# A change to a kernel

A Trainium2 kernel in Tile for eight cores. Each change is traced through the code before it is run; then its result is given, and at the end why.

## The inputs

From the reference program:

~~~python
kernel_name = 'mk_adaln_d1_jaxref_r4_ba4b26'
~~~

The reference program's inputs, by name, type and shape, before any split over the cores:

~~~text
L0_attn_inputs: bfloat16 [8, 1024, 256]
L0_attn_w_in: bfloat16 [768, 256]
L0_attn_w_out: bfloat16 [256, 256]
L0_attn_b_out: bfloat16 [256]
L0_ffn_W_r: bfloat16 [256, 256]
L0_ffn_W_k: bfloat16 [256, 256]
L0_ffn_W_v: bfloat16 [256, 256]
L0_ffn_mu_r: bfloat16 [256]
L0_ffn_mu_k: bfloat16 [256]
L0_c: bfloat16 [8, 256]
L0_wmod: bfloat16 [256, 1536]
~~~

## The kernel

This version passes the check below.

~~~python
import concourse.bass as bass
import concourse.tile as tile
from concourse import mybir
from concourse.libnrt import ArmIdentity, get_dma_mask_from_physical, logical_to_physical_core_id
BF = mybir.dt.bfloat16
F32 = mybir.dt.float32
ALU = mybir.AluOpType
ACT = mybir.ActivationFunctionType
AX = ("core_a", "core_b", "hbm")
NB = 8
H, HD = 16, 16
EPS = 1e-5
def input_shard_spec():
    return {"L0_attn_inputs": (AX, None, None), "L0_c": (AX, None)}
def _target(arm):
    base = arm.logical - arm.logical % 8
    phys = logical_to_physical_core_id(base)
    return phys, ArmIdentity(phys, n=128).pa
def kernel(tc, ins, outs):
    nc = tc.nc
    x_d, w_in_d, w_out_d, b_out_d = (ins[k] for k in ("L0_attn_inputs", "L0_attn_w_in", "L0_attn_w_out", "L0_attn_b_out"))
    wr_d, wk_d, wv_d = ins["L0_ffn_W_r"], ins["L0_ffn_W_k"], ins["L0_ffn_W_v"]
    mur_d, muk_d, c_d, wmod_d = ins["L0_ffn_mu_r"], ins["L0_ffn_mu_k"], ins["L0_c"], ins["L0_wmod"]
    out_d = outs[0]
    RING = 2
    DVE_RATE, PE_RATE = 0.9, 0.32
    ACCS = 1
    LAG = 4
    import contextlib
    with contextlib.ExitStack() as st:
        cst = st.enter_context(tc.sbuf_pool(name="cst", bufs=1))
        wk = st.enter_context(tc.sbuf_pool(name="wk", bufs=5))
        pp = st.enter_context(tc.sbuf_pool(name="pp", bufs=LAG + 4))
        ps_s = st.enter_context(tc.psum_pool(name="ps_s", bufs=RING))
        ps_a = st.enter_context(tc.psum_pool(name="ps_a", bufs=ACCS))
        ps_m = st.enter_context(tc.psum_pool(name="ps_m", bufs=8 - ACCS - 2 * RING))
        st.enter_context(tc.manual_schedule())
        xs = cst.tile([128, NB, 256], BF, name="xs")
        xv = x_d[0, :, :].rearrange("(b p) d -> p b d", p=128)
        win = cst.tile([128, 6, 256], BF, name="win")
        wiv = w_in_d[:, :].rearrange("(k p) d -> p k d", p=128)
        wmod = cst.tile([128, 2, 1536], BF, name="wmod")
        wmv = wmod_d[:, :].rearrange("(k p) e -> p k e", p=128)
        ccol = cst.tile([128, 2], BF, name="ccol")
        bcol = cst.tile([128, 2], BF, name="bcol")
        mur = cst.tile([128, 2], BF, name="mur")
        muk = cst.tile([128, 2], BF, name="muk")
        wout = cst.tile([128, 2, 256], BF, name="wout")
        wr = cst.tile([128, 2, 256], BF, name="wr")
        wkk = cst.tile([128, 2, 256], BF, name="wkk")
        wv = cst.tile([128, 2, 256], BF, name="wv")
        nc.sync.dma_start(out=xs[:, 0:2, :], in_=xv[:, 0:2, :])
        nc.scalar.dma_start(out=ccol[:], in_=c_d[0, :].rearrange("(k p) -> p k", p=128))
        nc.sync.dma_start(out=win[:, 0:2, :], in_=wiv[:, 0:2, :])
        nc.sync.dma_start(out=wmod[:, :, 0:512], in_=wmv[:, :, 0:512])
        nc.sync.dma_start(out=win[:, 2:4, :], in_=wiv[:, 2:4, :])
        nc.sync.dma_start(out=win[:, 4:6, :], in_=wiv[:, 4:6, :])
        nc.sync.dma_start(out=xs[:, 2:4, :], in_=xv[:, 2:4, :])
        nc.sync.dma_start(out=wmod[:, :, 512:1536], in_=wmv[:, :, 512:1536])
        for t, d in ((bcol, b_out_d), (mur, mur_d), (muk, muk_d)):
            nc.sync.dma_start(out=t[:], in_=d[:].rearrange("(k p) -> p k", p=128))
        for t, d in ((wout, w_out_d), (wr, wr_d), (wkk, wk_d), (wv, wv_d)):
            nc.sync.dma_start(out=t[:], in_=d[:, :].rearrange("(k p) d -> p k d", p=128))
        nc.sync.dma_start(out=xs[:, 4:8, :], in_=xv[:, 4:8, :])
        onesb = cst.tile([128, 512], BF, name="onesb")
        nc.vector.memset(onesb[:], 1.0)
        ident = cst.tile([128, 128], BF, name="ident")
        nc.gpsimd.affine_select(out=ident[:], in_=onesb[:, 0:128], compare_op=ALU.is_equal, fill=0.0, base=0,
                                pattern=[[-1, 128]], channel_multiplier=1)
        neghalf = cst.tile([128, 4], F32, name="neghalf")
        nc.gpsimd.memset(neghalf[:], -0.5)
        hm8 = cst.tile([128, 8], F32, name="hm8")
        nc.gpsimd.memset(hm8[:], 0.25)
        nc.gpsimd.affine_select(out=hm8[:], in_=hm8[:], compare_op=ALU.is_ge, fill=0.0, base=0,
                                pattern=[[-16, 8]], channel_multiplier=1)
        nc.gpsimd.affine_select(out=hm8[:], in_=hm8[:], compare_op=ALU.is_ge, fill=0.0, base=15,
                                pattern=[[16, 8]], channel_multiplier=-1)
        hm = cst.tile([128, 4], F32, name="hm")
        nc.vector.tensor_tensor(out=hm[:], in0=hm8[:, 0:4], in1=hm8[:, 4:8], op=ALU.add)
        KT = cst.tile([128, 2, 1024], BF, name="KT")
        QM = cst.tile([128, NB, 2, 4, 128], BF, name="QM")
        V = cst.tile([128, NB, H, HD + 1], BF, name="V")
        h2T = cst.tile([128, 2, 1026], BF, name="h2T")
        xb = cst.tile([128, NB, 256], BF, name="xb")
        y = cst.tile([128, NB, 256], BF, name="y")
        rec = cst.tile([128, NB, H], F32, name="rec")
        recv = cst.tile([128, 8, NB, 256], BF, name="recv")
        flag = cst.tile([1, 16], F32, name="flag")
        flags = cst.tile([1, 8, 16], F32, name="flags")
        flagi = cst.tile([1, 1], mybir.dt.int32, name="flagi")
        def warm(out, n):
            nc.tensor.matmul(out, lhsT=onesb[:, 0:128], rhs=onesb[:, 0:n], start=True, stop=True, skip_group_check=True)
        wu = ps_s.tile([128, 512], F32, name="wu", tag="S")
        for _ in range(6):
            warm(wu[:], 512)
        sil = cst.tile([128, 2, 2], BF, name="sil")
        def mod_col(out, m):
            for k in range(2):
                nc.tensor.matmul(out, lhsT=wmod[:, k, m * 128:(m + 1) * 128], rhs=sil[:, k, :], start=(k == 0), stop=(k == 1))
        modT = cst.tile([128, 12], F32, name="modT")
        winT = cst.tile([128, 2, 768], BF, name="winT")
        def ln_stats(src, name):
            st6 = wk.tile([128, 6], F32, name=name + "st", tag=name + "st")
            nc.vector.bn_stats(out=st6[:], in_=src)
            mv = wk.tile([128, 2], F32, name=name + "mv", tag=name + "mv")
            nc.vector.bn_aggr(out=mv[:], in_=st6[:])
            ve = wk.tile([128, 1], F32, name=name + "ve", tag=name + "ve")
            nc.vector.tensor_scalar(out=ve[:], in0=mv[:, 1:2], scalar1=EPS, scalar2=None, op0=ALU.add)
            yield
            rs = wk.tile([128, 1], F32, name=name + "rs", tag=name + "rs")
            nc.gpsimd.tensor_tensor(out=rs[:], in0=ve[:], in1=neghalf[:, 0:1], op=ALU.pow)
            yield mv[:, 0:1], rs[:]
        mv1 = cst.tile([128, NB, 2], F32, name="mv1")
        ve1 = cst.tile([128, NB], F32, name="ve1")
        rs1 = cst.tile([128, NB], F32, name="rs1")
        def ln1_moments(i):
            st6 = wk.tile([128, 6], F32, name="l1st", tag="l1st")
            nc.vector.bn_stats(out=st6[:], in_=xs[:, i, :])
            nc.vector.bn_aggr(out=mv1[:, i, :], in_=st6[:])
        def ln1_rstd(lo, hi):
            nc.vector.tensor_scalar(out=ve1[:, lo:hi], in0=mv1[:, lo:hi, 1], scalar1=EPS, scalar2=None, op0=ALU.add)
            nc.gpsimd.tensor_tensor(out=rs1[:, lo:hi], in0=ve1[:, lo:hi], in1=neghalf[:, 0:hi - lo], op=ALU.pow)
        def ln_apply(src, mv, rs, name):
            xn = wk.tile([128, 256], BF, name=name + "xn", tag=name + "xn")
            nc.vector.tensor_scalar(out=xn[:], in0=src, scalar1=mv, scalar2=rs, op0=ALU.subtract, op1=ALU.mult)
            return xn
        def to_T(xn, dst, sc, bi, name, act=False):
            pts = [ps_m.tile([128, 2, 128], BF, name=name, tag="m") for _ in range(2 if act else 1)] * (1 if act else 2)
            for k in range(2):
                nc.tensor.transpose(pts[k][:, k, :], xn[:, k * 128:(k + 1) * 128], ident[:])
            for k in range(2):
                if act and k == 0:
                    nc.scalar.activation(out=dst(k), in_=pts[k][:, k, :], func=ACT.Identity, scale=sc[:, k:k + 1], bias=bi[:, k:k + 1])
                else:
                    nc.vector.tensor_scalar(out=dst(k), in0=pts[k][:, k, :], scalar1=sc[:, k:k + 1], scalar2=bi[:, k:k + 1],
                                            op0=ALU.mult, op1=ALU.add)
        hmx = cst.tile([128, 4, 128], BF, name="hmx")
        def mask_q(i, q):
            nc.vector.tensor_tensor(out=QM[:, i], in0=q.unsqueeze(2).to_broadcast([128, 2, 4, 128]),
                                    in1=hmx[:].unsqueeze(1).to_broadcast([128, 2, 4, 128]), op=ALU.mult)
        def prep(b, early=False):
            xn = []
            for i in (b, b + 1):
                xn.append(ln_apply(xs[:, i, :], mv1[:, i, 0:1], rs1[:, i:i + 1], "l1"))
                if i == b:
                    yield 0, 0.26, 0
            yield 0, 0.64, 0.26
            hT = wk.tile([128, 2, 2, 128], BF, name="hT", tag="hT")
            pts = [ps_m.tile([128, 2, 2, 128], BF, name="phT", tag="m") for _ in range(2 if early else 1)] * (1 if early else 2)
            for k in range(2):
                for i in range(2):
                    nc.tensor.transpose(pts[k][:, k, i, :], xn[i][:, k * 128:(k + 1) * 128], ident[:])
            for k in range(2):
                sc, bi = modT[:, 2 + k:3 + k], modT[:, k:k + 1]
                if early and k == 0:
                    nc.scalar.activation(out=hT[:, k], in_=pts[k][:, k], func=ACT.Identity, scale=sc, bias=bi)
                else:
                    nc.vector.tensor_scalar(out=hT[:, k], in0=pts[k][:, k], scalar1=sc, scalar2=bi, op0=ALU.mult, op1=ALU.add)
            if early:
                yield
            else:
                yield 0, 0, 0.26
            tok = slice(b * 128, (b + 2) * 128)
            qk = []
            for s in range(2):
                pk = ps_m.tile([128, 2, 256], F32, name="pqk", tag="m")
                qk.append(pk)
                for g in range(2):
                    if not early and s + g:
                        yield 0, 0.6 * g, 0.26
                    for k in range(2):
                        nc.tensor.matmul(pk[:, g, :], lhsT=winT[:, k, s * 256 + g * 128:s * 256 + (g + 1) * 128],
                                         rhs=hT[:, k].rearrange("p b q -> p (b q)"), start=(k == 0), stop=(k == 1))
                if s == 0 and early:
                    qT = wk.tile([128, 2, 256], BF, name="qT", tag="qT")
                    nc.scalar.activation(out=qT[:], in_=pk[:], func=ACT.Copy)
                elif s == 0:
                    qT = wk.tile([128, 2, 256], BF, name="qT", tag="qT")
                    nc.vector.tensor_copy(out=qT[:], in_=pk[:])
                    if b == 2:
                        mask_q(2, qT[:, :, 0:128])
                elif early:
                    nc.scalar.activation(out=KT[:, :, tok], in_=pk[:], func=ACT.Copy)
                else:
                    nc.vector.tensor_copy(out=KT[:, :, tok], in_=pk[:])
            q4 = qT[:].rearrange("p g (b q) -> p b g q", b=2)
            if early:
                for i in range(2):
                    mask_q(i, q4[:, i])
                    if i == 0:
                        yield
            elif b == 2:
                yield
                mask_q(3, q4[:, 1])
            else:
                for e in range(4):
                    if e % 2 == 0:
                        yield 0, 0.53, 0
                    nc.vector.tensor_scalar(out=QM[:, b:b + 2, :, e, :], in0=q4, scalar1=hm[:, e:e + 1], scalar2=None, op0=ALU.mult)
                done.add(f"q{b}")
            yield 0, 0, 0.26
            pv = ps_m.tile([128, 2, 256], F32, name="pv", tag="m")
            for i in range(2):
                for k in range(2):
                    nc.tensor.matmul(pv[:, i, :], lhsT=hT[:, k, i, :], rhs=winT[:, k, 512:768], start=(k == 0), stop=(k == 1))
                if i == 0 and not early:
                    yield 0, 0.6, 0.26
            if b < 4:
                yield
            nc.vector.tensor_copy(out=V[:, b:b + 2, :, 0:HD], in_=pv[:].rearrange("p b (h d) -> p b h d", h=H))
        def ln1_late():
            for i in (6, 7):
                ln1_moments(i)
                yield 0, 0.45, 0
            ln1_rstd(6, NB)
            yield 3, 0, 0
        W = {}
        gates = cst.tile([128, 4], F32, name="gates")
        mus = cst.tile([128, 8], F32, name="mus")
        bbc = cst.tile([128, 256], BF, name="bbc")
        def weights2():
            pm = ps_m.tile([128, 8, 2], F32, name="pmod", tag="m")
            for m in range(4, 12):
                mod_col(pm[:, m - 4], m)
                if m == 7:
                    yield 0, 0.07, 0.2
            nc.vector.tensor_reduce(out=modT[:, 4:12], in_=pm[:], op=ALU.add, axis=mybir.AxisListType.X)
            yield 0, 0.85, 0
            nc.vector.tensor_scalar(out=modT[:, 8:10], in0=modT[:, 8:10], scalar1=1.0, scalar2=None, op0=ALU.add)
            sgs, abs_ = [], []
            for o, m, f in ((0, 4, 1.0), (2, 10, 0.5)):
                sg = cst.tile([128, 2], F32, name=f"sg{o}")
                nc.vector.tensor_scalar(out=sg[:], in0=modT[:, m:m + 2], scalar1=0.0, scalar2=2.0 * f, op0=ALU.is_ge, op1=ALU.mult)
                ab = cst.tile([128, 2], F32, name=f"ab{o}")
                nc.vector.tensor_scalar(out=ab[:], in0=modT[:, m:m + 2], scalar1=-1.0, scalar2=0.25, op0=ALU.mult, op1=ALU.max)
                sgs.append(sg), abs_.append(ab)
            for o, m, f in ((0, 4, 1.0), (2, 10, 0.5)):
                nc.vector.tensor_tensor(out=abs_[o // 2][:], in0=modT[:, m:m + 2], in1=abs_[o // 2][:], op=ALU.max)
            for o, m in ((0, mur), (4, muk)):
                nc.vector.tensor_copy(out=mus[:, o:o + 2], in_=m[:])
                nc.vector.tensor_scalar(out=mus[:, o + 2:o + 4], in0=m[:], scalar1=-1.0, scalar2=1.0, op0=ALU.mult, op1=ALU.add)
            for o, m, f in ((0, 4, 1.0), (2, 10, 0.5)):
                nc.vector.scalar_tensor_tensor(out=gates[:, o:o + 2], in0=sgs[o // 2][:], scalar=-f, in1=abs_[o // 2][:], op0=ALU.add, op1=ALU.mult)
            yield 0, 0.45, 0
            bg = cst.tile([128, 2], F32, name="bg")
            nc.vector.tensor_tensor(out=bg[:], in0=bcol[:], in1=gates[:, 0:2], op=ALU.mult)
            bls = []
            for k in range(2):
                bl = cst.tile([128, 128], BF, name=f"bl{k}")
                nc.vector.tensor_scalar(out=bl[:], in0=onesb[:, 0:128], scalar1=bg[:, k:k + 1], scalar2=None, op0=ALU.mult)
                bls.append(bl)
            yield 0, 0.33, 0.13
            pb = ps_m.tile([128, 256], F32, name="pb", tag="m")
            for k in range(2):
                nc.tensor.matmul(pb[:, k * 128:(k + 1) * 128], lhsT=bls[k][:], rhs=ident[:], start=True, stop=True)
            nc.vector.tensor_copy(out=bbc[:], in_=pb[:])
            yield 0, 0.4, 0
            def tr(src, name):
                pt = ps_m.tile([128, 2, 256], BF, name=name, tag="m")
                for k in range(2):
                    for e in range(2):
                        nc.tensor.transpose(pt[:, k, e * 128:(e + 1) * 128], src[:, e, k * 128:(k + 1) * 128], ident[:])
                return pt
            for src, o, name in ((wout, 0, "woT"), (wv, 2, "wvT")):
                g = cst.tile([128, 2, 256], BF, name=name + "g")
                for e in range(2):
                    nc.vector.tensor_scalar(out=g[:, e, :], in0=src[:, e, :], scalar1=gates[:, o + e:o + e + 1], scalar2=None, op0=ALU.mult)
                yield 0, 0.33, 0.26
                pt = tr(g, name + "p")
                t = cst.tile([128, 2, 256], BF, name=name)
                nc.vector.tensor_copy(out=t[:], in_=pt[:])
                W[name] = t
                yield 0, 0.4, 0
            for src, name in ((wkk, "wkT"), (wr, "wrT")):
                pt = tr(src, name + "p")
                W[name] = cst.tile([128, 2, 256], BF, name=name)
                nc.vector.tensor_copy(out=W[name][:], in_=pt[:])
                yield 0, 0.33, 0.26
            for o, name in ((4, "wkT"), (0, "wrT")):
                W[name + "s"] = [cst.tile([128, 2, 256], BF, name=f"{name}{q}") for q in range(2)]
        def weights3():
            for o, name in ((4, "wkT"), (0, "wrT")):
                for q in range(2):
                    for k in range(2):
                        nc.gpsimd.tensor_scalar(out=W[name + "s"][q][:, k, :], in0=W[name][:, k, :], scalar1=mus[:, o + 2 * q + k:o + 2 * q + k + 1], scalar2=None, op0=ALU.mult)
                        yield 1, 0, 0, 0.89
        A = {}
        def normalise(i, acc, h0=0, h1=H):
            if i not in A:
                A[i] = cst.tile([128, H, HD], BF, name=f"A{i}")
            nc.vector.reciprocal(out=rec[:, i, h0:h1], in_=acc[:, :, HD])
            nc.vector.tensor_tensor(out=A[i][:, h0:h1], in0=acc[:, :, 0:HD], in1=rec[:, i, h0:h1].unsqueeze(2).to_broadcast([128, h1 - h0, HD]), op=ALU.mult)
        def next_xb(i):
            for b in ([0, 1] if i == 0 else [i + 1] if i + 1 < NB else []):
                nc.gpsimd.tensor_tensor(out=xb[:, b, :], in0=xs[:, b, :], in1=bbc[:], op=ALU.add)
                t_pool[0] += 0.62
        def post(i):
            pt = ps_m.tile([128, 2, 128], BF, name="paT", tag="m")
            Af = A[i][:].rearrange("p h d -> p (h d)")
            for k in range(2):
                nc.tensor.transpose(pt[:, k, :], Af[:, k * 128:(k + 1) * 128], ident[:])
            aT = wk.tile([128, 2, 128], BF, name="aT", tag="aT")
            if act_free[0]:
                nc.scalar.activation(out=aT[:], in_=pt[:], func=ACT.Copy)
            else:
                nc.vector.tensor_copy(out=aT[:], in_=pt[:])
            next_xb(i)
            yield 0, 1.2, 0.26
            po = ps_m.tile([128, 256], F32, name="po", tag="m")
            for k in range(2):
                nc.tensor.matmul(po[:], lhsT=aT[:, k, :], rhs=W["woT"][:, k, :], start=(k == 0), stop=(k == 1))
            x1 = wk.tile([128, 256], BF, name="x1", tag="x1")
            nc.vector.tensor_tensor(out=x1[:], in0=po[:], in1=xb[:, i, :], op=ALU.add)
            ln = ln_stats(x1[:], "l2")
            next(ln)
            yield 0, 0, 0, 0.55
            stats = next(ln)
            yield 0, 0.26, 0
            xn = ln_apply(x1[:], *stats, "l2")
            by_pe = "v" in done and t_dve[0] > t_pe[0] + 2.0
            by_pool = t_pool[0] < t_dve[0] + 0.5 and i < 6
            yield 0, 0.5 if by_pe or by_pool else 0.83, 0.13
            o = 2 + i * 128
            to_T(xn, lambda k: h2T[:, k, o:o + 128], modT[:, 8:10], modT[:, 6:8], "ph2T", act=act_free[0])
            now, prev = h2T[:, :, o:o + 128], h2T[:, :, o - 1:o + 127]
            kr = wk.tile([128, 2, 128], BF, name="kr", tag="kr")
            k2 = wk.tile([128, 2, 128], BF, name="k2", tag="k2")
            if by_pe:
                wks, wrs, hk, hr = W["wkTs"], W["wrTs"], (now, prev), (now, prev)
            else:
                d = wk.tile([128, 2, 128], BF, name="d", tag="d")
                if by_pool:
                    yield 0, 0, 0, 0.62
                (nc.gpsimd if by_pool else nc.vector).tensor_tensor(out=d[:], in0=now, in1=prev, op=ALU.subtract)
                yield 0, 1.05, 0
                xk = wk.tile([128, 2, 128], BF, name="xk", tag="xk")
                xr = wk.tile([128, 2, 128], BF, name="xr", tag="xr")
                for t, c in ((xk, 4), (xr, 0)):
                    for k in range(2):
                        nc.vector.scalar_tensor_tensor(out=t[:, k, :], in0=d[:, k, :], scalar=mus[:, c + k:c + k + 1], in1=prev[:, k, :], op0=ALU.mult, op1=ALU.add)
                wks, wrs, hk, hr = [W["wkT"]], [W["wrT"]], [xk], [xr]
            yield (0, 0, 0.26) if by_pe else (0, 0.67, 0.26)
            pk = ps_m.tile([128, 2, 128], F32, name="pfk", tag="m")
            last = 2 * len(hk) - 1
            for e in range(2):
                if e and by_pe:
                    yield 0, 0.67, 0.26
                for n, (q, k) in enumerate([(q, k) for q in range(len(hk)) for k in range(2)]):
                    nc.tensor.matmul(pk[:, e, :], lhsT=wks[q][:, k, e * 128:(e + 1) * 128], rhs=hk[q][:, k, :], start=(n == 0), stop=(n == last))
            if act_free[0]:
                nc.scalar.activation(out=kr[:], in_=pk[:], func=ACT.Relu)
                nc.scalar.activation(out=k2[:], in_=kr[:], func=ACT.Square)
            else:
                nc.vector.tensor_scalar(out=kr[:], in0=pk[:], scalar1=0.0, scalar2=None, op0=ALU.max)
                nc.vector.tensor_tensor(out=k2[:], in0=kr[:], in1=kr[:], op=ALU.mult)
            pr = ps_m.tile([128, 256], F32, name="pfr", tag="m")
            for q in range(len(hr)):
                yield 0, 0, 0.26, 0, int(q == len(hr) - 1)
                for k in range(2):
                    nc.tensor.matmul(pr[:], lhsT=hr[q][:, k, :], rhs=wrs[q][:, k, :], start=(q + k == 0), stop=(2 * q + k == last))
            t = wk.tile([128, 256], BF, name="t", tag="t")
            nc.scalar.activation(out=t[:], in_=pr[:], func=ACT.Tanh, scale=0.5)
            by_pool = t_pool[0] < t_dve[0] + 0.5 and i < 6
            yield 0, 0.34 if by_pool else 0.67, 0.26
            pv = ps_m.tile([128, 256], F32, name="pfv", tag="m")
            for e in range(2):
                nc.tensor.matmul(pv[:], lhsT=k2[:, e, :], rhs=W["wvT"][:, e, :], start=(e == 0), stop=(e == 1))
            u = wk.tile([128, 256], BF, name="u", tag="u")
            nc.vector.scalar_tensor_tensor(out=u[:], in0=t[:], scalar=1.0, in1=pv[:], op0=ALU.add, op1=ALU.mult)
            if by_pool:
                yield 0, 0, 0, 0.62
            (nc.gpsimd if by_pool else nc.vector).tensor_tensor(out=y[:, i, :], in0=x1[:], in1=u[:], op=ALU.add)
        t_dve, t_pool, t_pe, done, act_free = [0], [0], [0], set(), [False]
        aT7 = cst.tile([128, 2, 128], BF, name="aT7")
        def turn7(k):
            pt = ps_m.tile([128, 128], BF, name="paT", tag="m")
            nc.tensor.transpose(pt[:], A[NB - 1][:].rearrange("p h d -> p (h d)")[:, k * 128:(k + 1) * 128], ident[:])
            nc.vector.tensor_copy(out=aT7[:, k, :], in_=pt[:])
        def last_post(tell, rest, wu):
            i, o = NB - 1, 2 + (NB - 1) * 128
            def hot(*ns):
                for n in ns:
                    warm(wu[:, 0:n], n)
            rest(1)
            turn7(1)
            rest(1)
            next(tell)
            po = ps_m.tile([128, 256], F32, name="po", tag="m")
            for k in range(2):
                nc.tensor.matmul(po[:], lhsT=aT7[:, k, :], rhs=W["woT"][:, k, :], start=(k == 0), stop=(k == 1))
            x1 = wk.tile([128, 256], BF, name="x1", tag="x1")
            nc.vector.tensor_tensor(out=x1[:], in0=po[:], in1=xb[:, i, :], op=ALU.add)
            ln = ln_stats(x1[:], "l2")
            next(ln)
            stats = next(ln)
            next(tell, None)
            hot(512, 512)
            rest(3)
            xn = ln_apply(x1[:], *stats, "l2")
            hot(512, 512)
            to_T(xn, lambda k: h2T[:, k, o:o + 128], modT[:, 8:10], modT[:, 6:8], "ph2T", act=True)
            rest(9)
            hot(512)
            pks = [ps_m.tile([128, 128], F32, name="pfk", tag="m") for _ in range(2)]
            kr = wk.tile([128, 2, 128], BF, name="kr", tag="kr")
            k2 = wk.tile([128, 2, 128], BF, name="k2", tag="k2")
            for e in range(2):
                for n, (k, q) in enumerate(((0, 0), (0, 1), (1, 0), (1, 1)) if e else ((1, 0), (1, 1), (0, 0), (0, 1))):
                    nc.tensor.matmul(pks[e][:], lhsT=W["wkTs"][q][:, k, e * 128:(e + 1) * 128], rhs=h2T[:, k, o - q:o - q + 128], start=(n == 0), stop=(n == 3))
            nc.vector.tensor_scalar(out=kr[:, 0, :], in0=pks[0][:], scalar1=0.0, scalar2=None, op0=ALU.max)
            nc.scalar.activation(out=kr[:, 1, :], in_=pks[1][:], func=ACT.Relu)
            for e in range(2):
                nc.vector.tensor_tensor(out=k2[:, e, :], in0=kr[:, e, :], in1=kr[:, e, :], op=ALU.mult)
            pr = ps_m.tile([128, 256], F32, name="pfr", tag="m")
            n = 0
            for q in range(2):
                for k in range(2):
                    nc.tensor.matmul(pr[:], lhsT=h2T[:, k, o - q:o - q + 128], rhs=W["wrTs"][q][:, k, :], start=(n == 0), stop=(n == 3))
                    n += 1
            t = wk.tile([128, 256], BF, name="t", tag="t")
            nc.scalar.activation(out=t[:], in_=pr[:], func=ACT.Tanh, scale=0.5)
            pv = ps_m.tile([128, 256], F32, name="pfv", tag="m")
            for e in range(2):
                nc.tensor.matmul(pv[:], lhsT=k2[:, e, :], rhs=W["wvT"][:, e, :], start=(e == 0), stop=(e == 1))
            u = wk.tile([128, 256], BF, name="u", tag="u")
            nc.vector.scalar_tensor_tensor(out=u[:], in0=t[:], scalar=1.0, in1=pv[:], op0=ALU.add, op1=ALU.mult)
            nc.vector.tensor_tensor(out=y[:, i, :], in0=x1[:], in1=u[:], op=ALU.add)
        ov = out_d[:, :, :].rearrange("r (b p) d -> p r b d", p=128)
        with tc.collective(replica_groups=[list(range(8))], shared_outs=[recv[:], flags[:]], sems=NB + 1) as cc:
            def send(i, cc=cc):
                for arm in tc.SwitchCoreId([mybir.EngineType.Pool, mybir.EngineType.SP], n=128):
                    phys, pa = _target(arm)
                    r = arm.logical % 8
                    if r:
                        cc.remote_dma(recv[:, r, i, :], y[:, i, :], remote_sem=cc.sems[i], pid=pa.pnc, routing_id=pa.rid,
                                      dma_engine_mask=get_dma_mask_from_physical(int(arm), phys))
                    else:
                        if i == 0:
                            cc.wait_entry_barrier(synchronizes=[recv[:]])
                        tot = 0
                        for q in range(int(arm) // 8 * 8, int(arm) // 8 * 8 + 8):
                            if q != int(arm):
                                tot += bin(get_dma_mask_from_physical(q, int(arm))).count("1")
                        cc.wait_inc(cc.sems[i], tot, acquire=[recv[:, 1:8, i, :]])
                        nc.sync.dma_start(out=ov[:, 0, i, :], in_=y[:, i, :])
                        nc.sync.dma_start(out=ov[:, 1:8, i, :], in_=recv[:, 1:8, i, :])
            ext = cst.tile([128, 4], F32, name="ext")
            def extremes(part):
                r = rec[:, 0:NB - 1, :] if part == 0 else rec[:, NB - 1, :]
                r = r.rearrange("p b h -> p (b h)") if part == 0 else r
                nc.vector.tensor_reduce(out=ext[:, part:part + 1], in_=r, op=ALU.max, axis=mybir.AxisListType.X)
                nc.vector.tensor_reduce(out=ext[:, 2 + part:3 + part], in_=r, op=ALU.min, axis=mybir.AxisListType.X)
            def tell():
                extremes(1)
                low = wk.tile([128, 2], F32, name="low", tag="low")
                nc.vector.tensor_scalar(out=low[:], in0=ext[:, 2:4], scalar1=1e-25, scalar2=None, op0=ALU.is_lt)
                bad = wk.tile([128, 2], BF, name="bad", tag="bad")
                nc.vector.scalar_tensor_tensor(out=bad[:], in0=ext[:, 0:2], scalar=1e25, in1=low[:], op0=ALU.is_gt, op1=ALU.add)
                yield
                pf = ps_m.tile([1, 16], F32, name="pflag", tag="m")
                for k in range(2):
                    nc.tensor.matmul(pf[:], lhsT=bad[:, k:k + 1], rhs=onesb[:, 0:16], start=(k == 0), stop=(k == 1))
                nc.vector.tensor_copy(out=flag[:], in_=pf[:])
                cc.remote_dma_broadcast_einops(flags[:], flag[:], remote_sem=cc.sems[NB], repeat="R p f -> S p R f")
            units = [(i, j, g) for i in range(NB - 1) for j in [i] + list(range(i)) for g in range(2)]
            units += [(NB - 1, j, g) for g in range(2) for j in [NB - 1] + list(range(NB - 1))]
            N = len(units)
            run = [(i, g if i == NB - 1 else 0) for i, j, g in units]
            starts = {n for n in range(N) if n == 0 or run[n - 1] != run[n]}
            ends = {n for n in range(N) if n == N - 1 or run[n + 1] != run[n]}
            acc = {}
            pend = {}
            def scores(n, whole=False):
                i, j, g = units[n]
                S = ps_s.tile([128, 2, 4, 128], F32, name="S", tag="S")
                if whole:
                    warm(S[:, 0, 0:2].rearrange("p e q -> p (e q)"), 256)
                for t in range(2):
                    b = 64 * t
                    nc.tensor.matmul(S[:, t], lhsT=KT[b:b + 64, g, j * 128:(j + 1) * 128], rhs=QM[b:b + 64, i, g],
                                     start=True, stop=True, tile_position=(b, 0))
                P = pp.tile([128, 8, 128], BF, name="P", tag="P")
                nc.scalar.activation(out=P[:], in_=S[:].rearrange("p t e q -> p (t e) q"), func=ACT.Exp)
                if j == i:
                    nc.gpsimd.affine_select(out=P[:], in_=P[:], compare_op=ALU.is_ge, fill=0.0, base=0,
                                            pattern=[[0, 8], [1, 128]], channel_multiplier=-1)
                pend[n] = P
            def values(n):
                i, j, g = units[n]
                P = pend.pop(n)
                half = i == NB - 1
                first, last = n in starts, n in ends
                if first:
                    acc[0] = ps_a.tile([128, 8 if half else H, HD + 1], F32, name="acc", tag="acc")
                for e in range(8):
                    nc.tensor.matmul(acc[0][:, e if half else g * 8 + e, :], lhsT=P[:, e, :], rhs=V[:, j, g * 8 + e, :],
                                     start=(first and e == 0), stop=(last and e == 7), skip_group_check=True)
                if last:
                    normalise(i, acc[0], *((g * 8, g * 8 + 8) if half else ()))
            sts = [wk.tile([128, 6], F32, name="l1st", tag="l1st") for _ in range(2)]
            for b in range(2):
                nc.vector.bn_stats(out=sts[b][:], in_=xs[:, b, :])
            for b in range(2):
                nc.vector.bn_aggr(out=mv1[:, b, :], in_=sts[b][:])
            ln1_rstd(0, 1)
            th = cst.tile([128, 2], F32, name="th")
            nc.scalar.activation(out=th[:], in_=ccol[:], func=ACT.Tanh, scale=0.5)
            for e in range(4):
                nc.scalar.activation(out=hmx[:, e, :], in_=onesb[:, 0:128], func=ACT.Copy, scale=hm[:, e:e + 1])
            ch = cst.tile([128, 2], F32, name="ch")
            nc.vector.tensor_scalar(out=ch[:], in0=ccol[:], scalar1=0.5, scalar2=None, op0=ALU.mult)
            ln1_rstd(1, 2)
            silf = cst.tile([128, 2], F32, name="silf")
            nc.vector.scalar_tensor_tensor(out=silf[:], in0=th[:], scalar=1.0, in1=ch[:], op0=ALU.add, op1=ALU.mult)
            nc.vector.tensor_copy(out=sil[:, :, 0], in_=silf[:])
            nc.vector.tensor_tensor(out=sil[:, :, 1], in0=silf[:], in1=sil[:, :, 0], op=ALU.subtract)
            nc.gpsimd.memset(V[:, :, :, HD:HD + 1], 1.0)
            nc.gpsimd.memset(h2T[:, :, 0:2], 0.0)
            def turn_win(part):
                pT = ps_s.tile([128, 2, 256], BF, name="pwT", tag="S")
                for e in range(2):
                    for k in range(2):
                        nc.tensor.transpose(pT[:, e, k * 128:(k + 1) * 128], win[:, 2 * part + e, k * 128:(k + 1) * 128], ident[:])
                out, in_ = winT[:, :, part * 256:(part + 1) * 256].rearrange("p k (e f) -> p e k f", e=2), pT[:].rearrange("p e (k f) -> p e k f", k=2)
                if part == 0:
                    nc.scalar.activation(out=out, in_=in_, func=ACT.Copy)
                return out, in_
            turn_win(0)
            p01 = prep(0, True)
            next(p01)
            pm = ps_m.tile([128, 4, 2], F32, name="pmod", tag="m")
            for m in range(4):
                mod_col(pm[:, m], m)
            nc.vector.tensor_reduce(out=modT[:, 0:4], in_=pm[:], op=ALU.add, axis=mybir.AxisListType.X)
            next(p01)
            nc.vector.tensor_scalar(out=modT[:, 2:4], in0=modT[:, 2:4], scalar1=1.0, scalar2=None, op0=ALU.add)
            late = turn_win(1)
            next(p01)
            nc.vector.tensor_copy(out=late[0], in_=late[1])
            ln1_moments(2)
            ln1_moments(3)
            ln1_rstd(2, 4)
            next(p01)
            pT2 = ps_m.tile([128, 2, 256], BF, name="pwT2", tag="m")
            for e in range(2):
                for k in range(2):
                    nc.tensor.transpose(pT2[:, e, k * 128:(k + 1) * 128], win[:, 4 + e, k * 128:(k + 1) * 128], ident[:])
            nc.scalar.activation(out=winT[:, :, 512:768].rearrange("p k (e f) -> p e k f", e=2),
                                 in_=pT2[:].rearrange("p e (k f) -> p e k f", k=2), func=ACT.Copy)
            scores(0)
            scores(1)
            next(p01)
            p23 = prep(2)
            next(p23)
            next(p23)
            next(p23)
            scores(2)
            for _ in p01:
                pass
            EXP, S_ROW, S_ALL, PV, HOP = 0.904, 0.39, 0.55, 0.2, 0.2
            class Side:
                def __init__(self, name, gen, at, ready=0.0, dve=0.3, pe=0.0):
                    self.name, self.gen, self.at, self.ready, self.dve, self.pe = name, gen, at, ready, dve, pe
                    self.pool, self.act = 0, 0
            done.add("p2")
            sends, side, tanhs = [], [], [0]
            todo, hold = [], [0]
            used = [0.0]
            t_pe[0], t_dve[0], t_pool[0] = 1.8, 2.2, 2.5
            ends_at = {n: (n + 1) * EXP for n in range(-1, 3)}
            def advance(x, now):
                t_pe[0] = (max(t_pe[0], x.ready) if x.pe else t_pe[0]) + x.pe
                used[0] += x.pe
                if x.dve:
                    t_dve[0] = max(t_dve[0], t_pe[0] if x.pe else x.ready) + x.dve
                    x.ready = t_dve[0] + HOP
                if x.pool:
                    t_pool[0] = max(t_pool[0], x.ready) + x.pool
                    x.ready = t_pool[0] + HOP
                if x.act:
                    tanhs[0] += 1
                    x.ready = max(t_pe[0], ends_at.get(now - 1, 0)) + 0.4
                try:
                    w, x.dve, x.pe, x.pool, x.act = (*next(x.gen), 0, 0, 0)[:5]
                    x.at = now + w
                except StopIteration:
                    side.remove(x)
                    done.add(x.name)
                    if x.name[0] == "o":
                        sends.append((now + 4, int(x.name[1:])))
            def allowed(x, now):
                if x.at > now or x.name[0] in "ov" and "w" not in done or x.name == "p6" and "l" not in done:
                    return False
                if x.name[0] == "o" and [z for z in side if z.name[0] == "o"].index(x) > 3:
                    return False
                if x.pool:
                    return x.ready <= t_pe[0] + 1.3 and max(t_pool[0], x.ready) + x.pool <= ends_at[now - 1] + EXP + 1.0
                if x.pe == 0:
                    return max(t_dve[0] + 0.2, x.ready) <= t_pe[0] + 1.3
                return t_dve[0] <= t_pe[0] + 1.5 and max(t_pe[0], x.ready) + x.pe + S_ROW <= ends_at[now - 1] - 0.05
            def step(now):
                again = True
                while again:
                    again = False
                    for x in list(side):
                        if allowed(x, now):
                            advance(x, now)
                            again = True
            def flush_sends(now):
                for x in list(sends):
                    if x[0] <= now:
                        send(x[1])
                        sends.remove(x)
            for name, gen, at in (("p4", prep(4), 6), ("w", weights2(), 11), ("l", ln1_late(), 14), ("p6", prep(6), 24), ("v", weights3(), 30)):
                side.append(Side(name, gen, at))
            def rest(steps):
                for _ in range(steps):
                    if side:
                        advance(min(side, key=lambda x: x.ready), n)
                if not side:
                    flush_sends(n + 9)
            n = 3
            while n < N + LAG:
                if n < N:
                    i = units[n][0]
                    b = i // 2 * 2
                    while i > 3 and (f"q{b}" not in done or f"p{b}" not in done and units[n - LAG + 1][0] >= b):
                        advance([x for x in side if x.name == f"p{i // 2 * 2}"][0], n)
                if n >= LAG:
                    todo.append(n - LAG)
                if n == N - 6:
                    extremes(0)
                if n == N:
                    hold[0] = 0
                if hold[0] > 0:
                    hold[0] -= 1
                else:
                    for _ in range(2 if n < N else 9):
                        if not todo or hold[0] > 0 or todo[0] == 7 and n == todo[0] + LAG and units[todo[0]][0] == units[todo[0]][1]:
                            break
                        m = todo.pop(0)
                        values(m)
                        t_pe[0] += PV
                        if m in ends and m < N - 1:
                            t_dve[0] = max(t_dve[0], t_pe[0]) + 0.7
                            i, g = run[m]
                            if i < NB - 1:
                                side.append(Side(f"o{i}", post(i), n, t_dve[0] + HOP, 0.2, 0.13))
                            hold[0] = 1
                if n == N - 2:
                    turn7(0)
                used[0] = tanhs[0] = 0
                if n < N:
                    step(n)
                    whole = n > 6 and used[0] < 0.2 and t_pe[0] + S_ALL <= ends_at[n - 1]
                    scores(n, whole)
                    t_pe[0] = max(t_pe[0], ends_at[n - 2]) + (S_ALL if whole else S_ROW)
                    if units[n][1] == units[n][0]:
                        t_pool[0] = max(t_pool[0], ends_at[n - 1] + EXP) + 1.03
                    ends_at[n] = max(ends_at[n - 1], t_pe[0] + 0.05) + EXP + 0.264 * tanhs[0]
                for _ in range({3: 2, 4: 2, 5: 3, 7: 1}.get(n, 0)):
                    next(p23, None)
                    t_pe[0] += 0.26 * (n < 5)
                    t_dve[0] = max(t_pe[0], t_dve[0]) + 0.4
                if n == 5:
                    ln1_moments(4)
                    ln1_moments(5)
                    ln1_rstd(4, 6)
                    t_dve[0] += 0.9
                if n == N:
                    act_free[0] = True
                    rest(2)
                    wu = ps_s.tile([128, 512], F32, name="wu", tag="S")
                flush_sends(n)
                n += 1
            last_post(tell(), rest, wu)
            send(NB - 1)
            if side:
                rest(99)
            cc.wait_inc(cc.sems[NB], 16, acquire=[flags[:]])
        worst = wk.tile([1, 1], F32, name="worst", tag="worst")
        nc.vector.tensor_reduce(out=worst[:], in_=flags[:].rearrange("p r f -> p (r f)"), op=ALU.max, axis=mybir.AxisListType.X)
        nc.vector.tensor_copy(out=flagi[:], in_=worst[:])
        unsafe = nc.values_load(flagi[:], min_val=0, max_val=4096)
        with tc.If(unsafe != 0):
            later = cst.tile([128, 128], BF, name="later")
            nc.gpsimd.memset(later[:], 0.0)
            nc.gpsimd.affine_select(out=later[:], in_=later[:], compare_op=ALU.is_ge, fill=-1e38, base=0,
                                    pattern=[[-1, 128]], channel_multiplier=1)
            own = cst.tile([128, H], BF, name="own")
            nc.vector.tensor_tensor(out=own[:], in0=ident[:, 0:H], in1=ident[:, H:2 * H], op=ALU.add)
            nm = cst.tile([128, 128], BF, name="nm")
            nc.vector.memset(nm[:], 0.0)
            q8 = cst.tile([128, 2, 8, 128], BF, name="q8")
            nc.vector.memset(q8[:], 0.0)
            with tc.collective(replica_groups=[list(range(8))], shared_outs=[recv[:]], sems=NB) as cc2:
                for i in range(NB):
                    for t in range(2):
                        nc.vector.tensor_copy(out=q8[64 * t:64 * t + 64, :, 4 * t:4 * t + 4, :], in_=QM[64 * t:64 * t + 64, i])
                    negm = wk.tile([128, H], F32, name="negm", tag="negm")
                    n_keys = (i + 1) * 128
                    for h in range(H):
                        S = ps_s.tile([128, 1024], F32, name="Sq", tag="S")
                        for lo in range(0, n_keys, 512):
                            hi = min(lo + 512, n_keys)
                            nc.tensor.matmul(S[:, lo:hi], lhsT=q8[:, h // 8, h % 8, :], rhs=KT[:, h // 8, lo:hi], start=True, stop=hi < n_keys, skip_group_check=True)
                        nc.tensor.matmul(S[:, i * 128:n_keys], lhsT=ident[:], rhs=later[:], start=False, stop=True, skip_group_check=True)
                        nc.vector.tensor_reduce(out=negm[:, h:h + 1], in_=S[:, 0:n_keys], op=ALU.max, axis=mybir.AxisListType.X, negate=True)
                    nc.vector.tensor_copy(out=nm[:, 0:H], in_=negm[:])
                    nc.vector.tensor_tensor(out=nm[:, H:2 * H], in0=negm[:], in1=nm[:, 0:H], op=ALU.subtract)
                    pt = ps_m.tile([128, 128], BF, name="pnm", tag="m")
                    nc.tensor.transpose(pt[:], nm[:], ident[:])
                    nmT = wk.tile([128, 128], BF, name="nmT", tag="nmT", bufs=1)
                    nc.vector.tensor_copy(out=nmT[:], in_=pt[:])
                    nmx = wk.tile([128, H, 128], BF, name="nmx", tag="nmx", bufs=1)
                    nc.vector.tensor_tensor(out=nmx[:], in0=nmT[:].unsqueeze(1).to_broadcast([128, H, 128]),
                                            in1=own[:].unsqueeze(2).to_broadcast([128, H, 128]), op=ALU.mult)
                    a = ps_a.tile([128, H, HD + 1], F32, name="acc", tag="acc")
                    mine = [n for n, x in enumerate(units) if x[0] == i]
                    for n in mine:
                        _, j, g = units[n]
                        S = ps_s.tile([128, 2, 4, 128], F32, name="S", tag="S")
                        for t in range(2):
                            nc.tensor.matmul(S[:, t], lhsT=KT[:, g, j * 128:(j + 1) * 128], rhs=q8[:, g, 4 * t:4 * t + 4], start=True, stop=False)
                            nc.tensor.matmul(S[:, t], lhsT=onesb[:, 0:128], rhs=nmx[:, g * 8 + 4 * t:g * 8 + 4 * t + 4], start=False, stop=True)
                        P = pp.tile([128, 8, 128], BF, name="P", tag="P")
                        if j == i:
                            nc.vector.tensor_scalar(out=S[:], in0=S[:], scalar1=80.0, scalar2=None, op0=ALU.min)
                        nc.scalar.activation(out=P[:], in_=S[:].rearrange("p t e q -> p (t e) q"), func=ACT.Exp)
                        if j == i:
                            nc.gpsimd.affine_select(out=P[:], in_=P[:], compare_op=ALU.is_ge, fill=0.0, base=0,
                                                    pattern=[[0, 8], [1, 128]], channel_multiplier=-1)
                        for e in range(8):
                            h = g * 8 + e
                            nc.tensor.matmul(a[:, h, :], lhsT=P[:, e, :], rhs=V[:, j, h, :], start=(n == mine[0] and e == 0),
                                             stop=(n == mine[-1] and e == 7), skip_group_check=True)
                    normalise(i, a)
                    for _ in post(i):
                        pass
                    send(i, cc2)
~~~

## The check

Each version is built for the chip and then run in the instruction-level simulator with its race detector on. The run must end, and the outputs must be finite and agree with the reference within bounds. A version can fail by a data race, a semaphore race, a deadlock, NaN or inf, wrong values, a read of memory that it has not written, or a refusal by the build. The simulator fills memory that was never written with NaN and refuses most reads of bytes that still belong to an earlier tile. Tile gives a tile its slot at its first write; tiles of one tag take their slots in the order in which the code first writes them, while other ready work may be reordered; a deadlock over slots is found when the kernel is built.

## Change 1, to the kernel above

~~~diff
--- before.py
+++ after.py
@@ -475,9 +475,9 @@
                 S = ps_s.tile([128, 2, 4, 128], F32, name="S", tag="S")
                 if whole:
                     warm(S[:, 0, 0:2].rearrange("p e q -> p (e q)"), 256)
-                for t in range(2):
-                    b = 64 * t
-                    nc.tensor.matmul(S[:, t], lhsT=KT[b:b + 64, g, j * 128:(j + 1) * 128], rhs=QM[b:b + 64, i, g],
+                for t in range(4):
+                    b = 32 * t
+                    nc.tensor.matmul(S[:, t // 2, 2 * (t % 2):2 * (t % 2) + 2], lhsT=KT[b:b + 32, g, j * 128:(j + 1) * 128], rhs=QM[b:b + 32, i, g, 0:2],
                                      start=True, stop=True, tile_position=(b, 0))
                 P = pp.tile([128, 8, 128], BF, name="P", tag="P")
                 nc.scalar.activation(out=P[:], in_=S[:].rearrange("p t e q -> p (t e) q"), func=ACT.Exp)
~~~

### Trace

1. The diff has one hunk, in `scores`. The loop goes from two trips to four and `b` becomes 32·t. `lhsT` and `rhs` shrink from 64 to 32 partitions, and `rhs` takes only `0:2` of QM's head axis. The output becomes `S[:, t // 2, 2 * (t % 2):2 * (t % 2) + 2]`. Tag "S", the exp, the causal mask and all other buffers stay as they were.

2. Shapes. `rhs` is [32, 2, 128], so 256 moving columns. The output is [128, 2, 128] fp32, 1 KiB per partition. `lhsT` is [32, 128]. K=32 at rows 0, 32, 64 and 96 agrees with the start partitions of both operands, and the Trainium skill's tensor engine page lists those four positions. Operand shapes and the tile position give no refusal.

3. Coverage of S. The trips write S[:,0,0:2], S[:,0,2:4], S[:,1,0:2] and S[:,1,2:4]. All eight head columns are written before the exp reads them, so there is no unwritten read.

4. Flags. Each matmul has `start=True, stop=True`. The second start in a bank clears written-bits for the whole bank, but the first group is already closed and nothing accumulates on it. Its data stays. This closes.

5. Banks. S is [128, 2, 4, 128] fp32, 4 KiB per partition. `S[:, 0]` is 512 fp32 = 2 KiB, exactly one bank, and `S[:, 1]` is the next.
   - Before the change, t=0 (rows 0–63) wrote the first bank and t=1 (rows 64–127) the second, so the row tiles never shared a bank.
   - Now t=0 (rows 0–31) and t=1 (rows 32–63) both write the first bank, on all 128 output partitions. Likewise t=2 (rows 64–95) and t=3 (rows 96–127) both write the second.

6. Does anything order t=0 before t=1? Both are TensorE instructions with disjoint columns, issued back to back. They use disjoint row groups, so they run concurrently: the skill's tensor engine page gives start offsets of about 4 ns between such tiles, against at least 100 ns of streaming for 256 columns. The PSUM page says different row tiles may not access one bank at the same time, and that software must keep them apart. Completion in program order does not prevent the overlap. Tile gives two TensorE instructions queue order only, which does not suffice across row tiles. No instruction between the trips occupies both row groups: the next one after t=0 is t=1. The conflict stands from `scores(0)`, n=0, onwards.

7. `whole` path. The optional `warm` uses all 128 rows and writes S[:,0,0:2] first. Its rows overlap those of each later tile. It comes before t=0 and separates nothing between t=0 and t=1. No relief here.

8. Head contents. `hm8[p, c]` is 0.25 for 16c ≤ p ≤ 16c+15, and `hm` adds columns 0–3 to columns 4–7. So `hm[:, e]` is nonzero on partitions 16e..16e+15 and 64+16e..64+16e+15. QM is q times that mask, through `hmx` for blocks 0–3 and through `hm` for later ones.
   - t=0: partitions 0–31, e=0,1 are nonzero on 0–15 and 16–31. Correct for heads 0 and 1.
   - t=1: partitions 32–63 carry heads 2 and 3, whose mask columns are e=2,3. The slice `0:2` is zero there.
   - t=2: partitions 64–95, e=0,1. Correct for heads 4 and 5.
   - t=3: partitions 96–127 need e=2,3, so the slice is zero again.

9. Consequence. S is 0 for heads 2, 3, 6 and 7 of each group, so P = exp(0) = 1 before masking. Those heads become a plain mean over the causal keys. Denominators are counts from 1 to 1024, so `rec` is finite and between the thresholds of `tell`, and these heads do not trigger the fallback. Half the heads are wrong but finite, in every block.

10. Remaining places. The P ring, `values`, the accumulator and the collectives are untouched. The last unit, n = N−1, runs the same four trips. Slots for tag "S" are still taken at the first write in code order, and the exp still releases them. No new wait appears, so no deadlock.

11. Ranking. Two faults hold on every schedule: the shared-bank writes by concurrent row tiles (step 6), met at the first `scores(0)` while the kernel runs, and the zeroed heads (step 8), seen only when the outputs are compared. The bank conflict is met first. Forecast: a PSUM bank conflict between the t=0 and t=1 score matmuls is reported as a race; failing that report, the values would differ from the reference.

Verdict before the run: it fails with a data race (chance of passing: 2 in 100).

### Result

The version failed with a data race.

~~~text
concourse.bass_interp.WorkerRaceCondition: Worker process crashed during simulation: 1 (exit code 1), 2 (exit code 1), 3 (exit code 1), 4 (exit code 1), 5 (exit code 1), 6 (exit code 1), 7 (exit code 1), 8 (exit code 1)
Worker 1 raised bass_rust.PsumBankConflict: PSUM bank conflict (core 0): PE WRITE(S_274) and the earlier PE WRITE(S_274) both use PSUM bank 2, partitions 0-31, and nothing orders them: the earlier instruction is PE instruction #78 and engine PE is only synchronized with PE instructions through #68. PSUM collision: two Tensor Engine matmuls from different row tiles (stationary operands at SBUF partitions 0 and 32, tiling mode 32x128) write the same PSUM bank quadrant (partitions 0-127 and 0-127) without ordering. The PE array runs different row tiles of one tiling mode concurrently; on trn2 thi [cut]
Prior Instruction I-275 :  PE Matmult wait:S[DVE_88]>=24 out=[dt.float32@S_274_set:[[1024, 128], [1, 256]]] in=[dt.bfloat16@QM_154_set:[[8192, 32], [1, 256]], dt.bfloat16@KT_153_set:[[2048, 32], [1, 128]]] start_tensor_calc=True stop_tensor_calc=True tile_size=(32, 128) tile_position=(0, 0) ldweights=False  layer=timed_kernel
Current Instruction I-276 :  PE Matmult out=[dt.float32@S_274_set+256:[[1024, 128], [1, 256]]] in=[dt.bfloat16@QM_154_set+262144:[[8192, 32], [1, 256]], dt.bfloat16@KT_153_set+65536:[[2048, 32], [1, 128]]] start_tensor_calc=True stop_tensor_calc=True tile_size=(32, 128) tile_position=(32, 0) ldweights=False  layer=timed_kernel
Prior Instruction Traceback:
File "kernel.py", line 550, in kernel
scores(0)
File "kernel.py", line 480, in scores
nc.tensor.matmul(S[:, t // 2, 2 * (t % 2):2 * (t % 2) + 2], lhsT=KT[b:b + 32, g, j * 128:(j + 1) * 128], rhs=QM[b:b + 32, i, g, 0:2],
~~~

## Trying a fix

Step 6 found this: `S_274` instructions I-275 (row 0) and I-276 (row 32) both write bank 2; PE is synchronized only through #68, the earlier write is #78. One `S` has two banks for four row tiles. Step 8's zero heads come from `0:2`, mended at the same `rhs`.

~~~diff
--- before.py
+++ after.py
@@ -473,13 +473,14 @@
             def scores(n, whole=False):
                 i, j, g = units[n]
-                S = ps_s.tile([128, 2, 4, 128], F32, name="S", tag="S")
-                if whole:
-                    warm(S[:, 0, 0:2].rearrange("p e q -> p (e q)"), 256)
-                for t in range(4):
-                    b = 32 * t
-                    nc.tensor.matmul(S[:, t // 2, 2 * (t % 2):2 * (t % 2) + 2], lhsT=KT[b:b + 32, g, j * 128:(j + 1) * 128], rhs=QM[b:b + 32, i, g, 0:2],
-                                     start=True, stop=True, tile_position=(b, 0))
                 P = pp.tile([128, 8, 128], BF, name="P", tag="P")
-                nc.scalar.activation(out=P[:], in_=S[:].rearrange("p t e q -> p (t e) q"), func=ACT.Exp)
+                for r in range(2):
+                    S = ps_s.tile([128, 2, 4, 128], F32, name="S", tag="S")
+                    if whole and r == 0:
+                        warm(S[:, 0, 0:2].rearrange("p e q -> p (e q)"), 256)
+                    for t in range(2):
+                        b = 64 * r + 32 * t
+                        nc.tensor.matmul(S[:, t, 0:2], lhsT=KT[b:b + 32, g, j * 128:(j + 1) * 128], rhs=QM[b:b + 32, i, g, 2 * t:2 * t + 2],
+                                         start=True, stop=True, tile_position=(b, 0))
+                    nc.scalar.activation(out=P[:, 4 * r:4 * r + 4, :].rearrange("p (t e) q -> p t e q", t=2), in_=S[:, :, 0:2, :], func=ACT.Exp)
                 if j == i:
                     nc.gpsimd.affine_select(out=P[:], in_=P[:], compare_op=ALU.is_ge, fill=0.0, base=0,
~~~

The two S tiles of a unit hold four banks, one per row tile; an exp releases each slot before its next writer. PSUM stays at eight banks: four S, one accumulator, three others. The slices give P heads 0 to 7 in order from nonzero mask columns. New risks are the four-dimensional exp patterns and twice as many S slot turns; every earlier turn of a tile from `scores` is released by an exp issued before it, so neither weighs much. Chance of passing: 88 in 100.

The patched version passed the check.

The run confirms that the patched version builds and meets the reference with no race reported; it was not run on a chip. The patch cures both faults and keeps all four 32-row tiles. It gives up the single exp per unit, now two exps of four heads, and the one ring slot per unit: a unit now takes both slots of tag "S", so the next unit's matmuls wait for this unit's exps. The bank split and the mask slice were not tested apart.

## Why change 1 failed

The deciding rule, in the message and on the Trainium skill's PSUM page, is that different row tiles may not write one bank and quadrant at once; disjoint columns do not help. Before the change, each of the two row tiles had its own bank of S, which protected these lines.

The slice adds a rule of its own: each row tile must meet the mask columns that are nonzero on its partitions.

A chip would be harmed: the PSUM page measured error 1004 for two row tiles writing one bank and quadrant, at four or more fp32 columns per matmul. Here there are 256.

The trace in hindsight. The forecast was right. Step 6 decided it, on the banks laid out in step 5, and the run met the conflict at `scores(0)` as forecast. The result bears out that queue order between two TensorE instructions does not suffice here. The zeroed heads of steps 8 and 9 were not run to a comparison, since the conflict stopped the run first; by the code the slice `0:2` does meet zero mask columns on partitions 32 to 63 and 96 to 127. The patched version does not have that fault, since its `rhs` takes `2 * t:2 * t + 2`, with t restarting at 0 in each half.

To carry over. When a matmul is split into more row tiles, work out which PSUM bank each tile's output falls in: row tiles that can run at the same time and write the same partition quadrants need separate banks, even when their columns are disjoint. Then check that each row slice still meets the mask columns that are nonzero on it.
